# A change to a kernel

A Trainium2 kernel in raw Bass. Each change is traced through the code before it is run; then its result is given, and at the end why.

## The inputs

From the reference program:

~~~python
kernel_name = 'mk_gnn_ffn_d2_gnn_r8_d787f3'
~~~

The reference program's inputs, by name, type and shape:

~~~text
x: float32 [6250, 256]
src: int32 [106250]
dst: int32 [106250]
edge_weight: float32 [106250]
L0_ffn_Wr: float32 [256, 8]
L0_ffn_br: float32 [8]
L0_ffn_ln_g: float32 [8, 256]
L0_ffn_ln_b: float32 [8, 256]
L0_ffn_W1: float32 [8, 256, 1024]
L0_ffn_b1: float32 [8, 1024]
L0_ffn_W2: float32 [8, 1024, 256]
L0_ffn_b2: float32 [8, 256]
L1_gnn_W1: float32 [256, 256]
L1_gnn_b1: float32 [256]
L1_gnn_W2: float32 [256, 256]
L1_gnn_b2: float32 [256]
L1_gnn_gamma: float32 [256]
L1_gnn_beta: float32 [256]
L1_ffn_attention_mask: float32 [8, 1, 1, 512]
L1_ffn_wr: float32 [256, 1]
L1_ffn_br: float32 [1]
L1_ffn_w1: float32 [256, 1024]
L1_ffn_b1: float32 [1024]
L1_ffn_w2: float32 [1024, 256]
L1_ffn_b2: float32 [256]
~~~

## The kernel

This version passes the check below. Parts that the changes do not touch are left out, as marked.

~~~python
# ... lines 1 to 3 stand in the diff
P = 128
ALU = mybir.AluOpType
ACT = mybir.ActivationFunctionType
F32 = mybir.dt.float32
BF16 = mybir.dt.bfloat16
I32 = mybir.dt.int32
I16 = mybir.dt.int16
AX = mybir.AxisListType
FAR = 1.0e6
# ... lines 13 to 16 left out
        self.engine, self.sem, self.n, self.loop, self.k = engine, sem, 0, None, 0
# ... lines 18 to 29 left out
        _, _, per = self.loop
# ... lines 31 to 33 left out
def gnn_program(nc, x, src, dst, edge_weight, Wr, br, ln_g, ln_b, W1, b1, W2, b2,
                gW1, gb1, gW2, gb2, gamma, beta, fwr, fbr, fw1, fb1, fw2, fb2, out):
    N, D = x.shape
    E = src.shape[0]
    NE, H = W1.shape[0], W1.shape[2]
    T = -(-N // P)
    LAST = N - (T - 1) * P
    KC = D // P
    HC = H // P
# ... lines 43 to 49 left out
    NIT = -(-NI // P)
# ... lines 51 to 55 left out
    EP = 125
# ... lines 57 to 70 left out
    CH = 7
    NCH = T // CH
    assert CH * NCH == T
    PP = 2 * P
    NT = 2 * ((2 * N - NE) // PP + NE)
# ... lines 76 to 82 stand in the diff
        def sem(name):
            return ctx.enter_context(nc.semaphore(name))
        def dram(name, shape, dt=F32):
            return nc.dram_tensor(name, shape, dt).ap()
        raw = dram("edges_as_given", [NBLK, 3, P], I32)
        rec = dram("edge_blocks", [NBLK, 3, P], I32)
# ... lines 89 to 91 left out
        x2_t = dram("residual_rows", [FPAD, D])
# ... lines 93 to 97 left out
        reg_a = sb("reg_a", [P, NE * KC * H])
        reg_b = sb("reg_b", [P, NE * HC * D])
# ... lines 100 to 108 left out
        WRS = sb("wrs", [P, KC, NE])
# ... lines 110 to 112 left out
        etab = sb("etab", [1, NT + 4], I32)
        slot_t = sb("slot_t", [P, 3 * (NT + 2)])
        XACCf = reg_a[:, 0:T * (D + 1)]
        XACC = XACCf.rearrange("p (t d) -> p t d", d=D + 1)
        X = XACC[:, :, 0:D]
        W1B = [reg_a[:, k * KC * H:(k + 1) * KC * H].rearrange("p (c h) -> p c h", c=KC) for k in range(2)]
# ... lines 119 to 122 left out
        w2s = reg_b[:, :].rearrange("p (e c d) -> p e c d", e=NE, c=HC)
        w2ff = reg_b[:, :]
        recs = reg_b[:, T * D:T * D + NIT * 3 * P].bitcast(I32).rearrange("p (k a j) -> p k a j", k=NIT, a=3)
# ... lines 126 to 131 left out
        SRCI = tables[:, 2 * NIP:3 * NIP].bitcast(I32)
# ... lines 133 to 137 left out
        fw1s = tables[:, 0:KC * H].rearrange("p (c h) -> p c h", c=KC)
        fw2s = tables[:, KC * H:KC * H + HC * D].rearrange("p (c d) -> p c d", c=HC)
# ... lines 140 to 142 left out
        def carve(start, *sizes):
            views, at = [], start
            for n in sizes:
                views.append(work[:, at:at + n])
                at += n
            assert at <= WORK
            return views
        DSTR, SRCR, DSTF, HIB, CMPD, CMPS, PADM, PADR = carve(0, EC + 2, EC, EC + 2, EC, EC // 2, EC // 2, W, 3 * P)
        DSTR, SRCR, PADR = DSTR.bitcast(I32), SRCR.bitcast(I32), PADR.bitcast(I32)
# ... lines 152 to 156 left out
        assert T * (D + 1) + (OHR + 8) * P <= NE * KC * H and OHR % 4 == 0 and NI % 4 == 0
        G, BOH8 = carve(0, UM * W, 2 * 246)
# ... lines 159 to 162 left out
        BOH8 = [b_[:, 1:10, :] for b_ in BOHP]
# ... lines 164 to 173 left out
        assert 24 * P + NIT * P // 2 <= NE * KC * H - T * (D + 1) and 24 * P + 8 * T <= NE * KC * H - T * (D + 1)
# ... lines 175 to 178 left out
        BLKF, BLKT = reg_b[0:1, at:at + NIP], reg_b[0:1, at + NIP:at + 2 * NIP].bitcast(I32)
        assert at + 2 * NIP <= NE * HC * D
# ... lines 181 to 183 left out
        SROW = ta[:, 8 * P:8 * P + NIT * P].bitcast(I32).rearrange("p (k j) -> p k j", j=P)
        SROWF = ta[:, 0:NIT * P].rearrange("p (k j) -> p k j", j=P)
        BSRC = tables[:, 3 * NIP:4 * NIP].bitcast(I32)
# ... lines 187 to 191 left out
        assert T * D + 3 * QW <= NE * HC * D and QW <= NE * D
        XR, XT, ZB = carve(0, 2 * CH * D, 2 * D, 2 * D)
        XR = XR.rearrange("p (s t d) -> p s t d", s=2, d=D)
        XT = XT.rearrange("p (s c n) -> p s c n", s=2, c=KC)
        ZB = ZB.rearrange("p (s d) -> p s d", s=2)
        TE = T * NE
        LG, PR, EQ, OHB, TOT, INC, TI = carve(0, TE, TE, TE, 2 * TE, 2 * TE, 2 * TE, 4 * T)
        A_OH = work[:, 0:8 * P]
        at = 9 * TE + 4 * T
        B_OH, C_OH = work[:, at:at + 16 * NT], work[:, at + 16 * NT:at + 24 * NT]
        assert 8 * P <= 3 * TE and at + 24 * NT <= WORK
# ... lines 203 to 205 left out
        INV = dict(moe=0, ffn=2 * T)
        IDT = INC[:, TE:TE + T]
        GT = INC[:, TE + T:TE + 3 * T].rearrange("p (s t) -> p s t", s=2)
        PR3, EQ3, LG3 = (a_.rearrange("p (t e) -> p t e", e=NE) for a_ in (PR, EQ, LG))
        OH1, OH2 = (OHB[:, k * TE:(k + 1) * TE].rearrange("p (t e) -> p t e", e=NE) for k in range(2))
# ... lines 211 to 221 stand in the diff
        GB2X = tb[:, (KC + 7) * D:(KC + 8) * D + 1]
        GW2X = tb[:, (KC + 8) * D + 1:(KC + 8) * D + 1 + KC * (D + 1)].rearrange("p (c d) -> p c d", c=KC)
        assert T * (D + 1) + (KC + 8) * D + 1 + KC * (D + 1) <= NE * HC * D
        FBR = BRB[:, NE:NE + 1]
        gate_t, gidx_t, sidx_t = (slot_t[:, k * (NT + 2):(k + 1) * (NT + 2)] for k in range(3))
        gidx_t, sidx_t = gidx_t.bitcast(I32), sidx_t.bitcast(I32)
# ... lines 228 to 232 left out
        PIDX = sm(32).bitcast(I32)
        POS, JUNK = sm(8), sm(64)
        CNT = sm(104)
        FIXS = sm(52)
        START1, START2, BASE, DELTA = (sm(T + 1) for _ in range(4))
        SEL = sm(8 * (MIX1 - MIX0))
        J14 = sm(NIT)
        ZERO = sm(2 * NT)
# ... lines 241 to 244 left out
        EPSC, EPSC2, ZEROC, PCOL = sm(1), sm(1), sm(1), sm(1)
        VAR2, RS1 = sm(T), sm(T)
        SGN = sm(T - 1)
        J7 = sm(NIT)
        ST, STI, BLF, ENF, NB49, INCL, OFF, KK, DK, TJ = (sm(T + 1) for _ in range(10))
        BSEL, KSL, ATB, ATK, ATC = (sm(NIT) for _ in range(5))
        BLKI = sm(NIT).bitcast(I32)
# ... lines 252 to 262 stand in the diff
        DISORDER = sm(1).bitcast(I32)
        assert taken[0] <= SMALL, taken[0]
        ps = [ctx.enter_context(nc.psum_tensor(f"bank{k}", [P, 512], F32)) for k in range(8)]
        sems = {}
        def z(name):
            if name not in sems:
                sems[name] = ctx.enter_context(nc.semaphore(name))
            return sems[name]
        def nodes(a, c, n=CH):
            return a[c * CH * P:(c * CH + n) * P, :].rearrange("(t p) d -> p t d", p=P)
        def row1(a, n):
            return a.rearrange("(a n) -> a n", a=1).to_broadcast([P, n])
# ... lines 275 to 282 left out
        NORMS = dict(ln0=("a", 0), ln1=("a", 1), ln3=("a", 2), ln5=("a", 3), ln4=("b", 0))
        def norms(tag, what, c=0):
            which, before = NORMS[tag]
            return z(f"norm_{what}_{which}"), c + before * NCH
# ... lines 287 to 290 left out
        def rows_out(k, before, n=None):
            each = (NCH + 1 - k) // 2
            return z(f"rows_out{k}"), 16 * (before * each + (each if n is None else n))
# ... lines 294 to 330 left out
        assert NFT * P <= N
        SEARCH = [(28, 3), (25, 3), (22, 3), (19, 3), (16, 3), (13, 3), (10, 3), (7, 3), (4, 3), (1, 3), (0, 1)]
        MOE = dict(tag="moe", tiles=NT, tiles_before=0, bias=4 * NE, gelu=ACT.Gelu, table=xn2_t, target=x2_t)
        FFN = dict(tag="ffn", tiles=NFT, tiles_before=NT, bias=4 * NE + NE * HC, gelu=ACT.Gelu_apprx_tanh, table=xn4_t, target=out)
        TILES_BEFORE = dict(rt=0, c1=T, c2=2 * T)
        CONV = dict(p1=0, p2=1)
# ... lines 337 to 345 left out
        def per_node(a_, n=NE):
            return a_.rearrange("p (t o) -> p t o", o=1).to_broadcast([P, a_.shape[1], n])
        def per_column(a_, n):
            return a_.rearrange("p (o d) -> p o d", o=1).to_broadcast([P, n, a_.shape[1]])
# ... lines 350 to 363 left out
        def _(sp):
# ... lines 365 to 370 left out
            for c in range(NCH):
                n = CH - (c == NCH - 1)
                sp.dma_start(X[:, c * CH:c * CH + n, :], nodes(x, c, n)).then_inc(z(f"x_in{c}"), 16)
            sp.dma_start(X[0:LAST, T - 1, :], x[(T - 1) * P:N, :]).then_inc(z(f"x_in{NCH - 1}"), 16)
            full = (NBLK - 1) * P
            for a, arr in enumerate((dst, src, edge_weight.bitcast(I32))):
# ... lines 377 to 415 left out
            for c in range(NCH + 3):
                if c < NCH:
                    sp.wait_ge(z("s_add"), NPR)
                    sp.dma_start(nodes(x2_t, c), X[:, c * CH:(c + 1) * CH, :]).then_inc(z("x1_out"), 16)
                if c >= 3:
# ... lines 421 to 427 stand in the diff
            for k in range(2):
                sp.wait_ge(*rows_out(k, 0))
            for e in range(NE):
                sp.dma_start(w2s[:, e, :, :], W2[e].rearrange("(c p) d -> p c d", p=P)).then_inc(z("w2_in"), 16)
            sp.wait_ge(z("experts_set"), 1)
            for j in range(NT // 2):
                e = expert(SP_, j)
                if j >= 2:
                    sp.wait_ge(z("net_mm1"), (j - 1) * HC)
                sp.dma_start(W1B[j % 2], W1[bass.ds(e, 1), :, :].rearrange("o (c p) h -> p (o c) h", p=P)
                             ).then_inc(z(f"w1_in{j % 2}"), 16)
            for k in range(2):
                sp.wait_ge(z(f"net_added{k}"), 16 * (NT // 2))
            for c in range(NCH):
                sp.dma_start(X[:, c * CH:(c + 1) * CH, :], nodes(x2_t, c)).then_inc(z(f"x_in{c}"), 16)
# ... lines 443 to 465 left out
            relays("p2")
# ... lines 467 to 469 left out
            for c in range(NCH):
# ... lines 471 to 474 left out
                sp.dma_start(nodes(out, c, n), X[:, c * CH:c * CH + n, :]).then_inc(z("sum_out"), 16)
            sp.dma_start(out[(T - 1) * P:N, :], X[0:LAST, T - 1, :]).then_inc(z("sum_out"), 16)
# ... lines 477 to 480 left out
            for k in range(2):
                sp.wait_ge(z(f"net_added{k}"), 16 * ((NT + NFT) // 2))
        @block.gpsimd
        def _(pool):
# ... lines 485 to 489 left out
            g.iota(PCOL, [[0, 1]], base=0, channel_multiplier=1, **ok).then_inc(z("const"), 1)
# ... lines 491 to 499 left out
            with pool.If(disorder(POOL_) > 0):
# ... lines 501 to 503 left out
                with pool.Fori(0, NBLK) as b_:
                    pool.dma_start(EDGE[:, :], raw[bass.ds(b_, 1), :, :].rearrange("b a j -> j (b a)"),
                                   allow_slow_non_contiguous=True).then_inc(z("fix_in"), 16)
                    pool.wait_ge(z("fix_idx"), b_ + 1)
# ... lines 508 to 515 left out
                    pool.wait_ge(z("fix_in"), b_ * 64 + 80)
# ... lines 517 to 532 left out
            def network(tag, tiles, tiles_before, table, target, **_):
                pairs, before = tiles // 2, tiles_before // 2
                def gather(j):
                    if j:
                        pool.wait_ge(z("net_tr"), j + before)
                    for h in range(2):
                        g.indirect_dma_start(GX[:, h, :], None, table,
                                             bass.IndirectOffsetOnAxis(ap=gidx_t[:, 2 * j + h:2 * j + h + 1], axis=0)
                                             ).then_inc(z(f"net_in{h}"), 16)
# ... lines 542 to 552 stand in the diff
                for j in range(pairs):
                    if j + 3 < pairs:
                        gather(j + 3)
                    scatter(j)
            def gathers(tag, table):
                for b_ in range(NBLK):
                    u = b_ % UC
                    if b_ >= UC and b_ % 4 == 0:
                        pool.wait_ge(z(f"{tag}_free"), b_ - UC + 4)
                    g.indirect_dma_start(GC[:, u, 0:D], None, table,
                                         bass.IndirectOffsetOnAxis(ap=BSRC[:, b_:b_ + 1], axis=0)
                                         ).then_inc(z(f"conv_in{u // 4}"), 16)
            pool.wait_ge(z("s_add"), NPR)
            pool.wait_ge(z("x1_out"), 16 * (NCH + 1))
            for k in range(2):
                pool.wait_ge(*rows_out(k, 0))
# ... lines 569 to 575 stand in the diff
            pool.wait_ge(z("bsrc_set"), 1)
            gathers("p1", conv1_t)
            for k in range(2):
                pool.wait_ge(*rows_out(k, 2))
            gathers("p2", conv2_t)
# ... lines 581 to 584 left out
        def _(act):
# ... lines 586 to 600 left out
            for c in range(NCH + 1):
                if c < NCH:
                    ln_std("ln0", c)
                if c >= 1:
                    ln_apply("ln0", c - 1, lambda i: X[:, (c - 1) * CH + i, :], lambda i: XN[:, (c - 1) * CH + i, :])
            act.wait_ge(z("edges_f"), 1)
            act.wait_ge(z("small_set"), 1)
            for b in range(B_ACT, T):
                astep(a.activation(CMPS[0:EP, :], HIS[0:EP, :], ACT.Sign, bias=SGN[0:EP, b - 1:b], scale=-1.0,
                                   accum_out=CNT[0:EP, 52 + b:53 + b]))
# ... lines 611 to 620 left out
            for q in range(EARLY, NQ):
                if by_act(q):
                    k, user = q // 2 % 2, hots_user(q)
                    act.wait_ge(z("s_rel"), q + 1)
                    for b_ in range(4):
                        ins = a.activation(DISTA[:, k, b_, :], IOTA[:], ACT.Abs, bias=relative(q)[:, b_:b_ + 1],
# ... lines 627 to 636 left out
            def scale_onehots(tag, tiles, steps):
                for n in range(steps):
                    t = n % T
                    act.wait_ge(z("inv_oh"), INV[tag] + n + 1)
                    a.activation(B_OH[:, n % 8, 0:tiles], C_OH[:, n % 8, 0:tiles], ACT.Copy, scale=IDT[:, t:t + 1]
                                 ).then_inc(z(f"{tag}_scaled"), 1)
            def network(tag, tiles, tiles_before, bias, gelu, **_):
                pairs, before = tiles // 2, tiles_before // 2
                act.wait_ge(z("slots"), 1 + (tag == "ffn"))
# ... lines 646 to 652 stand in the diff
                        a.activation(HT[j % 2][:, k, :], ps[1 + k // 2][:, k % 2 * PP:(k % 2 + 1) * PP], gelu,
                                     bias=PT[:, bass.ds(col, 1)]).then_inc(z("net_gelu"), 1)
            def evacuate(tag, t):
                act.wait_ge(z("tile_tr"), t + 1 + TILES_BEFORE[tag])
# ... lines 657 to 660 left out
            for c in range(NCH + 1):
                if c < NCH:
                    ln_std("ln1", c, 0, True)
                if c >= 1:
                    ln_apply("ln1", c - 1, lambda i: X[:, (c - 1) * CH + i, :], lambda i: ACC[:, (c - 1) * CH + i, 0:D], 0,
# ... lines 666 to 672 left out
            scale_onehots("moe", NT, 2 * T)
            network(**MOE)
            for c in range(NCH + 1):
                if c < NCH:
                    ln_std("ln3", c)
                if c >= 1:
                    if c >= 3:
                        act.wait_ge(*rows_out((c - 1) % 2, 1, (c - 1) // 2))
                    ln_apply("ln3", c - 1, lambda i: X[:, (c - 1) * CH + i, :], lambda i: XR[:, (c - 1) % 2, i, :])
# ... lines 682 to 699 left out
            inv_root("di", RM)
# ... lines 701 to 710 left out
            target_hots("p2")
# ... lines 712 to 717 left out
            def normed4(t):
                act.wait_ge(*norms("ln4", "scale", t // CH + 1))
                row = a.activation(ACC[:, t, 0:D], X[:, t, :], ACT.Identity, bias=NB[:, 1, t:t + 1], scale=RS[:, 1, t:t + 1])
                ins = a.activation(X[:, t, :], X[:, t, :], ACT.Identity, bias=NB[:, 1, t:t + 1], scale=RS1[:, t:t + 1])
# ... lines 722 to 742 left out
        def _(v):
# ... lines 744 to 758 left out
            def ln_scale(tag, c, s=0, extra=None, twice=False, plus_one=None):
                w_ = slice(c * CH, (c + 1) * CH)
# ... lines 761 to 773 left out
                v.scalar_tensor_tensor(n, MV[:, s, w_, 0], -1.0, r, ALU.mult, ALU.mult).then_inc(norms(tag, "scale")[0], 1)
# ... lines 775 to 806 left out
            for b in range(1, T):
                step(v.tensor_scalar(CMPD[0:EP, :], HID[0:EP, :], float(b), None, ALU.is_lt, ALU.add,
                                     accum_out=CNT[0:EP, b:b + 1]))
            step(v.scalar_tensor_tensor(CMPD[0:EP, :], DSTF[0:EP, 0:EC], 0.0, DSTF[0:EP, 1:EC + 1], ALU.add, ALU.is_gt,
                                        accum_out=CNT[0:EP, 50:51]))
            v.engine_nop().then_inc(z("counted"), 1)
            for b in range(1, B_ACT):
                step(v.tensor_scalar(CMPD[0:EP, :], HIS[0:EP, :], float(b), None, ALU.is_lt, ALU.add,
                                     accum_out=CNT[0:EP, 52 + b:53 + b]))
            v.engine_nop().then_inc(z("counted"), 1)
            def attributes(st, nblk, j_of, groups, pair):
# ... lines 818 to 840 left out
                for k in range(groups):
                    v.tensor_scalar(JUNK[:, 0:T - 1], OFF[:, 1:T], j_of[:, k:k + 1], None, ALU.is_le, ALU.add,
                                    accum_out=BSEL[:, k:k + 1])
# ... lines 844 to 846 left out
                w_ = slice(0, groups)
# ... lines 848 to 876 left out
            with v.If(disorder(DVE_) > 0):
                fix = Chain(v, z("fix_step"))
                with v.Fori(0, NBLK) as b_:
                    fix.enter(b_, 0, 12)
                    v.wait_ge(z("fix_in"), b_ * 64 + 32)
                    v.wait_ge(z("fix_rank"), b_ * 2 + 1)
# ... lines 883 to 886 left out
                    v.wait_ge(z("fix_rank"), b_ * 2 + 2)
                    fix(v.scalar_tensor_tensor(JUNK[:, 0:T], ps[5][:, 0:T], 1.0, BOH[:, 0:T], ALU.mult, ALU.mult,
                                                accum_out=EF[:, 1:2]))
# ... lines 890 to 894 left out
                    v.wait_ge(z("fix_count"), b_ + 1)
# ... lines 896 to 904 left out
            row_out(lambda o_, i_: v.tensor_scalar(o_, i_, float(D), None, ALU.mult).then_inc(z("row_used"), 1),
# ... lines 906 to 956 left out
            def in_columns(a_, n):
                return a_.rearrange("p (j o) -> p j o", o=1).to_broadcast([P, a_.shape[1], n])
# ... lines 959 to 996 left out
            def pair_tables():
# ... lines 998 to 1002 left out
                for k in range(0, NIT, 3):
                    w_ = min(3, NIT - k)
# ... lines 1005 to 1009 left out
                    if k == 3:
                        at = 8 * MIX0 - 3 * P
                        step(v.tensor_scalar(SEL, bank[:, at:at + 8 * (MIX1 - MIX0)], float(NBA), None, ALU.is_ge))
# ... lines 1013 to 1016 left out
                step(v.scalar_tensor_tensor(BLKF[:, 0:NI], BLKT[:, 0:NI], -float(UC), BLKF[:, 0:NI], ALU.mult, ALU.add))
                step(v.tensor_scalar(ROW_C, BLKF[:, 0:NI], float(D + 1), None, ALU.mult))
                step(v.tensor_scalar(ENDS[:, 0:P], IOTA[:], 4.0, 3.0, ALU.mult, ALU.add))
                step(v.tensor_scalar(ENDS[:, P:NB4], IOTA[:, 0:NB4 - P], 4.0, 4.0 * P + 3.0, ALU.mult, ALU.add))
                v.tensor_tensor(CMPB, in_columns(ATK[:, 0:NIT], NB4), per_column(ENDS, NIT), ALU.is_le
                                ).then_inc(z("pair_diag"), 1)
                yield True
# ... lines 1024 to 1026 left out
                for part, (st, nblk, q0) in enumerate(((START1, NBA, 0), (START2, NBB, QUADS[0]))):
                    groups, n = GROUPS[part], 2 * QUADS[part]
                    for _ in attributes(st, nblk, J14, groups, True):
                        yield False
                    if part:
                        step(v.tensor_scalar(ATK[:, 0:groups], ATK[:, 0:groups], float(BASE2 // P), None, ALU.add))
                    w_ = slice(2 * q0, 2 * q0 + n)
                    for attr, to, scale in ((ATB, ROW_SA[:, w_], float(D + 1)), (ATK, ROW_SB[:, w_], 1.0),
                                            (ATC, CSP[:, w_], 1.0)):
                        diagonal(attr[:, 0:groups])
                        yield True
# ... lines 1038 to 1041 left out
            def s_relative(q):
                v.wait_ge(*landings(q))
                v.tensor_tensor(relative(q).rearrange("p (k s) -> p k s", s=2),
                                QG[landing(q)][:, :, D + 1].rearrange("p (k s) -> p k s", s=2),
                                in_columns(CSP[:, 2 * q:2 * q + 2], 2), ALU.subtract).then_inc(z("s_rel"), 1)
            def s_onehots(q):
# ... lines 1048 to 1051 left out
                v.tensor_tensor(hots(q), per_column(IOTA[:], 4),
                                in_columns(relative(q), P), ALU.is_equal).then_inc(z("s_oh"), 1)
# ... lines 1054 to 1104 left out
            def invert(tag, tiles, steps, value):
                low, high = (HILO[:, k, :, :].rearrange("p s t -> p (s t)") for k in (1, 0))
                for n in range(0, steps, 4):
# ... lines 1108 to 1110 left out
                    v.tensor_tensor(C_OH[:, k:k + m, 0:tiles], per_column(IOTA[:, 0:tiles], m), in_columns(high[:, n:n + m], tiles),
                                    ALU.is_equal).then_inc(z("inv_oh"), m)
                    v.tensor_tensor(A_OH[:, k:k + m, :], per_column(IOTA[:], m), in_columns(low[:, n:n + m], P), ALU.is_equal)
                    v.wait_ge(z("inv_oh"), INV[tag] + n + m)
                    v.tensor_tensor(B_OH[:, k:k + m, tiles:2 * tiles], C_OH[:, k:k + m, 0:tiles], in_columns(value[:, n:n + m], tiles),
                                    ALU.mult).then_inc(z("inv_gate"), m)
                v.wait_ge(z(f"{tag}_inv"), steps + 1)
# ... lines 1118 to 1124 stand in the diff
                v.engine_nop().then_inc(z("slots"), 1)
            def places(pos, n):
                step(v.tensor_copy(TII[:, 0, 0:n, :], pos[:, 0:n, :]))
                step(v.tensor_scalar(TII[:, 1, 0:n, :], TII[:, 0, 0:n, :], P - 1, None, ALU.bitwise_and))
                step(v.tensor_scalar(TII[:, 0, 0:n, :], TII[:, 0, 0:n, :], 7, None, ALU.arith_shift_right))
                step(v.tensor_copy(HILO[:, :, 0:n, :], TII[:, :, 0:n, :]))
            def network(tag, tiles, tiles_before, **_):
                pairs, before = tiles // 2, tiles_before // 2
                experts = tag == "moe"
                def normed(j, e):
                    v.wait_ge(z("net_tr"), j + 1 + before)
                    if j:
                        v.wait_ge(z("net_mm1"), (j + before) * HC)
                    if experts:
                        for c in range(KC):
                            ins = v.tensor_scalar(XE[:, c, :], ps[0][:, c * PP:(c + 1) * PP],
                                                  PT[:, bass.ds(e * KC + c, 1)],
                                                  PT[:, bass.ds(e * KC + (NE * KC + c), 1)], ALU.mult, ALU.add)
                    else:
# ... lines 1144 to 1160 stand in the diff
                        es[j] = expert(DVE_, j) if experts else None
                        normed(j, es[j])
                    if j >= 2:
                        result(j - 2, es.pop(j - 2))
            def score_parts():
                v.wait_ge(z("beta_in"), T)
                step(v.tensor_tensor(GFB, GAMB, FWRB, ALU.mult))
                yield
                for c in range(KC):
                    step(v.scalar_tensor_tensor(DUMP, GW2X[:, c, 0:D], 1.0, GFB, ALU.mult, ALU.mult,
                                                accum_out=GW2X[:, c, D:D + 1]))
                    yield
                step(v.scalar_tensor_tensor(DUMP, GB2X[:, 0:D], 1.0, GFB, ALU.mult, ALU.mult, accum_out=GB2X[:, D:D + 1]))
                v.engine_nop().then_inc(z("column_set"), 1)
                yield
                for total, row in ((MINUS_G, GFB), (MINUS_F, FWRB)):
                    step(v.tensor_reduce(total, row, AX.X, ALU.add))
                    step(v.tensor_scalar(total, total, -1.0, None, ALU.mult))
                    yield
# ... lines 1180 to 1185 stand in the diff
                    if i % 4 == 0:
                        offs = table_offsets(DVE_, ROW_D[:, i:i + 4], (T - 1) * (D + 1))
                    v.wait_ge(z(f"{tag}_mm"), i + 1)
                    if i:
                        v.wait_ge(z("conv_add"), CONV[tag] * NI + i)
                    acc = ACCf[:, bass.ds(offs[i % 4], D + 1)]
                    v.tensor_tensor(acc, acc, ps[i % 8][:, 0:D + 1], ALU.add).then_inc(z("conv_add"), 1)
                    if side is not None and i % 8 == 6:
                        next(side, None)
# ... lines 1195 to 1198 left out
            for c in range(NCH + 1):
                if c < NCH:
                    ln_stats("ln1", c, lambda i: X[:, c * CH + i, :])
# ... lines 1202 to 1221 left out
            step(v.tensor_tensor(LG3, l3, per_node(RS1), ALU.mult))
            step(v.tensor_tensor(LG3, LG3, per_column(BRB[:, 0:NE], T), ALU.add))
            step(v.tensor_reduce(RM, LG3, AX.X, ALU.max))
            step(v.tensor_tensor(LG3, LG3, per_node(RM), ALU.subtract))
# ... lines 1226 to 1231 stand in the diff
            step(v.tensor_reduce(RM, PR3, AX.X, ALU.add))
            step(v.reciprocal(RM, RM))
            step(v.tensor_tensor(PR3, PR3, per_node(RM), ALU.mult))
            def largest(oh, m):
                step(v.tensor_reduce(m, PR3, AX.X, ALU.max))
                step(v.tensor_tensor(EQ3, PR3, per_node(m), ALU.is_equal))
                step(v.tensor_tensor(EQ3, EQ3, per_column(DESC, T), ALU.mult))
                step(v.tensor_reduce(RM, EQ3, AX.X, ALU.max))
                step(v.tensor_tensor(oh, EQ3, per_node(RM), ALU.is_equal))
# ... lines 1241 to 1243 left out
            step(v.tensor_tensor(RM, GT[:, 0, :], GT[:, 1, :], ALU.add))
            step(v.reciprocal(RM, RM))
            for k, oh in enumerate((OH1, OH2)):
                step(v.tensor_tensor(GT[:, k, :], GT[:, k, :], RM, ALU.mult))
                step(v.tensor_tensor(oh, oh, per_node(VAL), ALU.mult))
# ... lines 1249 to 1252 left out
            step(v.memset(EQ, 1.0))
            step(v.tensor_tensor_scan(INC[:, 0:TE], EQ, EXC, 0.0, ALU.mult, ALU.add))
            step(v.tensor_tensor(EXC, INC[:, 0:TE], EXC, ALU.subtract))
            end, start = INC[:, 0:TE].rearrange(et, e=NE)[:, :, T - 1], EXC.rearrange(et, e=NE)[:, :, 0]
            step(v.tensor_tensor(TLN, end, start, ALU.subtract))
            step(v.tensor_scalar(TLN, TLN, float(PP - 1), None, ALU.add))
# ... lines 1259 to 1262 left out
            step(v.tensor_tensor(TOFF, TOFF, TLN, ALU.subtract))
            step(v.scalar_tensor_tensor(PB, TOFF, float(PP), start, ALU.mult, ALU.subtract))
            r3 = ps[0][:, 0:TE].rearrange("p (t e) -> p t e", e=NE)
            step(v.tensor_tensor(PA, r3, EXC.rearrange("p (e t) -> p t e", e=NE), ALU.add))
            step(v.tensor_tensor(PA, PA, per_column(PB, T), ALU.add))
            for k, oh in enumerate((OH1, OH2)):
                step(v.tensor_tensor(oh, oh, PA, ALU.mult))
                step(v.tensor_reduce(PK[:, k, :], oh, AX.X, ALU.add))
            step(v.tensor_scalar(RM, VAL, -FAR, FAR, ALU.mult, ALU.add))
            for k in range(2):
                step(v.tensor_tensor(PK[:, k, :], PK[:, k, :], RM, ALU.add))
            step(v.tensor_scalar(IDT, IOTA[:, 0:T], float(P), PCOL, ALU.mult, ALU.add))
            step(v.tensor_scalar(IDT, IDT, 1.0, None, ALU.add))
            places(PK, 2)
            ef = work[:, 0:NT // 2]
            step(v.tensor_scalar(ef, IOTA[:, 0:NT // 2], TOFF[:, 1:2], None, ALU.is_ge))
            for e in range(2, NE):
                step(v.scalar_tensor_tensor(ef, IOTA[:, 0:NT // 2], TOFF[:, e:e + 1], ef, ALU.is_ge, ALU.add))
            step(v.tensor_copy(etab[0:1, 0:NT // 2], ef[0:1, :]))
            v.engine_nop().then_inc(z("experts_set"), 1)
            invert("moe", NT, 2 * T, GT.rearrange("p s t -> p (s t)"))
            v.wait_ge(z("b2_in"), 16)
            network(**MOE)
            for c in range(NCH + 1):
                if c < NCH:
                    v.wait_ge(z(f"x_in{c}"), 16 * (2 + (c == NCH - 1)))
                    ln_stats("ln3", c, lambda i: X[:, c * CH + i, :])
# ... lines 1290 to 1296 left out
            item_sums("p1")
            v.wait_ge(z("conv_add"), NI)
            step(v.tensor_scalar(RM, ACC[:, :, D], 1.0, None, ALU.max))
            inv_root("di", DI, RM)
# ... lines 1301 to 1305 left out
            for t in range(T):
                if t >= 2:
                    v.wait_ge(z("relu1"), t - 1)
                product("c1", D, t, ZB[:, t % 2, :], GB1B).then_inc(z("lin1"), 1)
                v.tensor_tensor(X[:, t, :], X[:, t, :], BETB, ALU.add).then_inc(z("beta_in"), 1)
            v.memset(ACCf, 0.0).then_inc(z("acc_zero"), 1)
            for k in range(2):
# ... lines 1313 to 1319 stand in the diff
                v.wait_ge(*norms("ln5", "norm", c + 1))
                step(v.tensor_tensor(ACC[:, w_, 0:D], ACC[:, w_, 0:D], per_column(GAMB, CH), ALU.mult))
            for t in range((NCH + 2) * CH + 1):
# ... lines 1323 to 1333 left out
                if 0 <= c4 < NCH:
                    w_ = slice(c4 * CH, (c4 + 1) * CH)
                    if at == 3:
                        residual(c4)
                    if at == 4:
                        step(v.tensor_tensor(X[:, w_, :], X[:, w_, :], ACC[:, w_, 0:D], ALU.add))
                    if at == 5:
                        ln_stats("ln4", c4, lambda i: X[:, c4 * CH + i, :], 1)
                if t == (NCH + 1) * CH:
# ... lines 1343 to 1345 left out
                    step(v.tensor_tensor(WV, T1, WV, ALU.add))
            step(v.scalar_tensor_tensor(T1, MV[:, 1, :, 0], MINUS_F, WV, ALU.mult, ALU.add))
            step(v.tensor_tensor(T1, T1, RS[:, 1, :], ALU.mult))
            step(v.tensor_scalar(WV, T1, FBR, None, ALU.add))
            ROUND = [0]
            def counted(ins, n=1):
                ins.then_inc(z("cnt_set"), 1)
                ROUND[0] += 1
                v.wait_ge(z("cnt_sum"), ROUND[0])
                return ps[1][:, 0:n]
            def count(scores, bound, op):
                return counted(v.scalar_tensor_tensor(T1, scores, bound, VAL, op, ALU.mult, accum_out=CNTS[:, 0:1]))
            THR, SIGN, KTH, NEED = (SC[:, k:k + 1] for k in range(2, 6))
            CAND, KEEP = SC[:, 6:13], SC[:, 13:20]
            total = count(WV, ZEROC, ALU.is_ge)
# ... lines 1361 to 1378 stand in the diff
                step(v.tensor_tensor(THR, THR, SC[:, 20:21], ALU.max))
            step(v.tensor_scalar(THR, THR, SIGN, None, ALU.mult))
            total = count(WV, THR, ALU.is_gt)
            step(v.tensor_scalar(NEED, total, -1.0, float(KSEL), ALU.mult, ALU.add))
            step(v.scalar_tensor_tensor(EQ[:, 0:T], WV, THR, VAL, ALU.is_equal, ALU.mult))
            def prefix(n):
# ... lines 1385 to 1388 left out
                step(v.tensor_tensor(EXC[:, 0:T], INC[:, 0:T], EXC[:, 0:T], ALU.subtract))
# ... lines 1390 to 1392 left out
            step(v.scalar_tensor_tensor(RM, r, NEED, EQ[:, 0:T], ALU.is_lt, ALU.mult))
            step(v.scalar_tensor_tensor(T1, WV, THR, VAL, ALU.is_gt, ALU.mult))
            step(v.tensor_tensor(EQ[:, 0:T], RM, T1, ALU.add))
            r = prefix(2)
            step(v.tensor_scalar(IDT, IOTA[:, 0:T], float(P), PCOL, ALU.mult, ALU.add))
            step(v.scalar_tensor_tensor(RM, IDT, float(KSEL), r, ALU.add, ALU.subtract))
            step(v.tensor_tensor(T1, r, RM, ALU.subtract))
            step(v.tensor_tensor(T1, T1, EQ[:, 0:T], ALU.mult))
            step(v.tensor_tensor(T1, T1, RM, ALU.add))
            step(v.tensor_scalar(RM, VAL, -FAR, FAR, ALU.mult, ALU.add))
            step(v.tensor_tensor(PK[:, 0, :], T1, RM, ALU.add))
            step(v.tensor_tensor(WV, WV, EQ[:, 0:T], ALU.mult))
            step(v.tensor_scalar(IDT, IDT, 1.0, None, ALU.add))
            places(PK, 1)
            invert("ffn", NFT, T, WV)
# ... lines 1408 to 1410 left out
        def _(pe):
            def totals(c, at, tag):
                if tag == "d":
                    pe.wait_ge(z("counted"), 1)
                else:
                    pe.wait_ge(z("counted"), 2)
                    pe.wait_ge(z("a_step"), T - B_ACT)
                    pe.matmul(ps[0][:, 104:156], ONES[0:64, :], CNT[0:64, at:at + 52], start=True, stop=True)
                pe.matmul(ps[0][:, at:at + 52], ONES[:], CNT[:, at:at + 52], start=True, stop=True
# ... lines 1420 to 1436 left out
            with pe.If(disorder(PE_) > 0):
                pe.matmul(ps[5][:, 0:T], ONES[0:1, :], ST[0:1, 0:T], start=True, stop=False, skip_group_check=True
                          ).then_inc(z("fix_rank"), 1)
                with pe.Fori(0, NBLK) as b_:
                    pe.wait_ge(z("fix_tile"), b_ + 1)
                    pe.matmul(ps[5][:, 0:T], TRIB[:, 0, :], BOH[:, 0:T], start=False, stop=False,
                              skip_group_check=True).then_inc(z("fix_rank"), 1)
                    pe.wait_ge(z("fix_src"), b_ + 1)
                    pe.matmul(ps[6][:, 0:52], ONES[:], FIXS, start=False, stop=False, skip_group_check=True
                              ).then_inc(z("fix_count"), 1)
                    pe.wait_ge(z("fix_idx"), b_ + 1)
# ... lines 1448 to 1482 left out
            def sorted_sum(q):
                pe.wait_ge(*hots_made(q))
                pe.wait_ge(*landings(q))
                for pr in (2 * q, 2 * q + 1):
                    before = bank_user(pr)
                    if before is not None:
                        pe.wait_ge(z("s_add"), before + 1)
                    for k in range(2):
                        b_ = 2 * (pr % 2) + k
                        pe.matmul(ps[sum_bank(pr)][:, 0:D + 1], hots(q)[:, b_, :], QG[landing(q)][:, b_, 0:D + 1],
# ... lines 1493 to 1521 left out
            def tile_products(tag, t, width, rhs, bank, at, between=None):
                def transposes(t_):
                    if t_ >= 2:
                        pe.wait_ge(z("tile_xt"), t_ - 1 + TILES_BEFORE[tag])
                    for c in range(KC):
# ... lines 1527 to 1535 left out
                for c in range(KC):
                    ins = pe.matmul(ps[bank][:, at:at + width], XT[:, t % 2, c, :], rhs(c), start=(c == 0),
                                    stop=(c == KC - 1))
                ins.then_inc(z("tile_mm"), 1)
            def network(tag, tiles, tiles_before, **_):
                pairs, before = tiles // 2, tiles_before // 2
                experts = tag == "moe"
                def transposes(j):
                    for h in range(2):
                        pe.wait_ge(z(f"net_in{h}"), 16 * (j + 1 + before))
                    if j:
                        pe.wait_ge(z("net_xe"), j + before)
                    for h in range(2):
                        for c in range(KC):
                            ins = pe.transpose(ps[0][:, c * PP + h * P:c * PP + (h + 1) * P],
                                               GX[:, h, c * P:(c + 1) * P], IDENT[:])
                    ins.then_inc(z("net_tr"), 1)
                def product1(j):
                    pe.wait_ge(z("net_xe"), j + 1 + before)
                    if experts:
                        pe.wait_ge(z(f"w1_in{j % 2}"), 16 * (j // 2 + 1))
                    for k in range(HC):
                        if j and k % 2 == 0:
                            pe.wait_ge(z("net_gelu"), (j - 1 + before) * HC + k + 2)
                        for c in range(KC):
                            w_ = (W1B[j % 2] if experts else fw1s)[:, c, k * P:(k + 1) * P]
                            ins = pe.matmul(ps[1 + k // 2][:, k % 2 * PP:(k % 2 + 1) * PP], w_, XE[:, c, :],
                                            start=(c == 0), stop=(c == KC - 1))
# ... lines 1564 to 1577 stand in the diff
                for j in range(pairs + 1):
                    if j < pairs:
                        es[j] = expert(PE_, j) if experts else None
                        product1(j)
# ... lines 1582 to 1585 left out
            def inversion(tag, tiles, steps):
                pe.matmul(ps[2][:, 0:2 * tiles], ONES[0:1, :], ZERO[0:1, 0:2 * tiles], start=True, stop=False,
                          skip_group_check=True).then_inc(z(f"{tag}_inv"), 1)
                for n in range(steps):
                    pe.wait_ge(z(f"{tag}_scaled"), n + 1)
                    pe.wait_ge(z("inv_gate"), INV[tag] + n + 1)
                    pe.matmul(ps[2][:, 0:2 * tiles], A_OH[:, n % 8, :], B_OH[:, n % 8, 0:2 * tiles], start=False,
# ... lines 1593 to 1626 left out
            inversion("moe", NT, 2 * T)
# ... lines 1628 to 1639 left out
            item_products("p2")
# ... lines 1641 to 1646 left out
            for n, (_, bits) in enumerate([(0, 1)] + SEARCH + [(0, 1)]):
                pe.wait_ge(z("cnt_set"), n + 1)
                w_ = (1 << bits) - 1
                pe.matmul(ps[1][:, 0:w_], ONES[:], CNTS[:, 0:w_], start=True, stop=True).then_inc(z("cnt_sum"), 1)
            for n in range(2):
                pe.wait_ge(z("mark_set"), n + 1)
                pe.matmul(ps[0][:, 0:T], TRI[:], EQ[:, 0:T], start=True, stop=True)
                pe.matmul(ps[1][:, 64:64 + T], ONES[:], EQ[:, 0:T], start=True, stop=True).then_inc(z("mark_rank"), 1)
# ... lines 1655 to 1660 left out
def kernel(**inputs):
    import numpy as _np
    import concourse.bacc as _bacc
    from concourse import mybir as _mybir
    from concourse.bass_utils import run_bass_kernel_spmd as _run
# ... lines 1666 to 1677 left out
~~~

## The check

Each version is built for the chip and then run in the instruction-level simulator with its race detector on. The run must end, and the outputs must be finite and agree with the reference within bounds. A version can fail by a data race, a semaphore race, a deadlock, NaN or inf, wrong values, a read of memory that it has not written, or a refusal by the build. The simulator fills memory that was never written with NaN and refuses most reads of bytes that still belong to an earlier tile. The race detector takes semaphore waits and drains, with what follows from them, as order. Queue order serves between TensorE's matmuls and transposes, except in the row-tile case below; on another engine it does not order a compute instruction's write after an earlier compute instruction's read, whatever the distance. It also counts as data races, when nothing orders them, two engines on one PSUM bank and 32-partition quadrant, reads included; two matmuls from different row tiles of one tiling mode into one bank and quadrant; and two Pool instructions in which different Q7 cores both read or both write the same 16 partitions, the cores being counted from each operand's start partition. A wait on an engine's compute instruction covers its earlier compute instructions. Most reads of SBUF or PSUM bytes last written under another tensor's name are refused, padding included.

## Change 1, to the kernel above

~~~diff
--- before.py
+++ after.py
@@ -1,3 +1,4 @@
+import itertools
 from contextlib import ExitStack
 import concourse.bass as bass
 from concourse import mybir
@@ -76,7 +77,7 @@
     KSEL = max(1, N // 2) - 1
     NF = -(-KSEL // P)
     FLAST = KSEL - (NF - 1) * P
-    FPAD = T * P + P
+    FPAD = T * P + 2 * P
     with ExitStack() as ctx:
         def sb(name, shape, dt=F32):
             return ctx.enter_context(nc.sbuf_tensor(name, shape, dt))
@@ -211,11 +212,11 @@
         EXC, PA = TOT[:, 0:TE], TOT[:, TE:2 * TE].rearrange("p (t e) -> p t e", e=NE)
         HILO = TI[:, 0:4 * T].rearrange("p (h s t) -> p h s t", h=2, s=2)
         TII = EQ[:, 0:4 * T].bitcast(I32).rearrange("p (h s t) -> p h s t", h=2, s=2)
-        HTB, GX, XE, YO, HS = carve(0, HC * PP, 2 * D, KC * PP, 2 * D, D)
+        HTB, GX, XE, YO, HS = carve(0, HC * PP, 2 * D, KC * PP, 4 * D, D)
         HT = [h_.rearrange("p (c n) -> p c n", c=HC) for h_ in (HTB, tables[:, 4096:4096 + HC * PP])]
         GX = GX.rearrange("p (h d) -> p h d", h=2)
         XE = XE.rearrange("p (c n) -> p c n", c=KC)
-        YO = YO.rearrange("p (h d) -> p h d", h=2)
+        YO = YO.rearrange("p (b h d) -> p b h d", b=2, h=2)
         tb = reg_b[:, T * (D + 1):]
         GW1 = tb[:, 0:KC * D].rearrange("p (c d) -> p c d", c=KC)
         GB1B, GAMB, BETB, FB2B, FWRB, GFB, DUMP = (tb[:, (KC + k) * D:(KC + k + 1) * D] for k in range(7))
@@ -252,11 +253,13 @@
         STI = STI.bitcast(I32)
         VAL = sm(T)
         WV = sm(T)
+        HITS = EQ[:, 0:7 * T].rearrange("p (k t) -> p k t", t=T)
         RM, PK = sm(T), sm(2 * T).rearrange("p (s t) -> p s t", s=2)
         DESC, TOFF, TLN, PB = (sm(NE) for _ in range(4))
         TLI = sm(NE).bitcast(I32)
         SC = sm(24)
         CNTS = sm(7)
+        BITS, SOME = CNT[:, 0:77].bitcast(I32).rearrange("p (r k) -> p r k", k=7), START1[:, 0:T]
         MINUS_G, MINUS_F = sm(1), sm(1)
         EDGE = sm(3).bitcast(I32)
         EF, EI = sm(4), sm(3).bitcast(I32)
@@ -421,7 +424,7 @@
                     sp.wait_ge(*norms("ln1", "norm", c - 2))
                     sp.dma_start(nodes(xn2_t, c - 3), ACC[:, (c - 3) * CH:(c - 2) * CH, 0:D]
                                  ).then_inc(z(f"rows_out{(c - 3) % 2}"), 16)
-            sp.dma_start(x2_t[T * P:FPAD, :], X[:, 0, :]).then_inc(z("x1_out"), 16)
+            sp.dma_start(x2_t[T * P:FPAD, :].rearrange("(k p) d -> p k d", p=P), X[:, 0:2, :]).then_inc(z("x1_out"), 16)
             sp.wait_ge(z("x1_out"), 16 * (NCH + 1))
             sp.wait_ge(*norms("ln1", "norm", NCH))
             sp.wait_ge(z("tile_mm"), T)
@@ -542,11 +545,12 @@
                 def scatter(j):
                     for h in range(2):
                         pool.wait_ge(z("net_out"), 2 * (j + before) + h + 1)
-                        if j or h:
-                            pool.wait_ge(z(f"net_added{1 - h}"), 16 * (j + before + h))
+                        if j and h == 0:
+                            for k in range(2):
+                                pool.wait_ge(z(f"net_added{k}"), 16 * (j + before))
                         g.indirect_dma_start(target, bass.IndirectOffsetOnAxis(
                             ap=sidx_t[:, 2 * j + h:2 * j + h + 1], axis=0),
-                            YO[:, h, :], None, compute_op=ALU.add).then_inc(z(f"net_added{h}"), 16)
+                            YO[:, j % 2, h, :], None, compute_op=ALU.add).then_inc(z(f"net_added{h}"), 16)
                 pool.wait_ge(z("slots"), 1 + (tag == "ffn"))
                 for j in range(min(3, pairs)):
                     gather(j)
@@ -569,7 +573,7 @@
             network(**MOE)
             for k in range(2):
                 pool.wait_ge(z(f"net_added{k}"), 16 * (NT // 2))
-            pool.wait_ge(z("net_mm2"), NT // 2)
+            pool.wait_ge(z("net_mm2"), NT)
             g.memset(ACCf, 0.0).then_inc(z("acc_zero"), 1)
             for k in range(2):
                 pool.wait_ge(*rows_out(k, 1))
@@ -646,7 +650,7 @@
                 for j in range(pairs):
                     e = expert(ACT_, j) if tag == "moe" else None
                     if j >= 2:
-                        act.wait_ge(z("net_mm2"), j - 1 + before)
+                        act.wait_ge(z("net_mm2"), 2 * (j - 1 + before))
                     for k in range(HC):
                         col = bias + k if e is None else e * HC + (bias + k)
                         act.wait_ge(z("net_mm1"), (j + before) * HC + k // 2 * 2 + 2)
@@ -1118,7 +1122,11 @@
                 r, free = A_OH.rearrange("p s n -> p (s n)")[:, 0:tiles], B_OH.rearrange("p s n -> p (s n)")[:, 0:tiles]
                 step(v.tensor_scalar(r, ps[2][:, 0:tiles], 1.0, 0.0, ALU.subtract, ALU.max))
                 step(v.tensor_copy(gidx_t[:, 0:tiles], r))
-                step(v.tensor_scalar(free, ps[2][:, 0:tiles], 0.0, SC[:, 0:1], ALU.is_equal, ALU.mult))
+                for h in range(2):
+                    ins = v.tensor_scalar(free.rearrange("p (j h) -> p j h", h=2)[:, :, h],
+                                          ps[2][:, 0:tiles].rearrange("p (j h) -> p j h", h=2)[:, :, h],
+                                          0.0, SC[:, h:h + 1], ALU.is_equal, ALU.mult)
+                step(ins)
                 step(v.scalar_tensor_tensor(r, ps[2][:, 0:tiles], -1.0, free, ALU.add, ALU.add))
                 step(v.tensor_copy(sidx_t[:, 0:tiles], r))
                 step(v.tensor_copy(gate_t[:, 0:tiles], ps[2][:, tiles:2 * tiles]))
@@ -1144,17 +1152,16 @@
                         ins = v.tensor_copy(XE.rearrange("p c n -> p (c n)"), ps[0][:, 0:KC * PP])
                     ins.then_inc(z("net_xe"), 1)
                 def result(j, e):
-                    v.wait_ge(z("net_mm2"), j + 1 + before)
-                    if j:
-                        for h in range(2):
-                            v.wait_ge(z(f"net_added{h}"), 16 * (j + before))
                     b_ = B2B[:, bass.ds(e * D, D)] if experts else FB2B
-                    v.tensor_tensor(YO, ps[5 + j % 2][:, :].rearrange("p (h d) -> p h d", h=2), per_column(b_, 2),
-                                    ALU.add).then_inc(z("net_y"), 1)
-                    v.wait_ge(z("net_y"), j + 1 + before)
                     for h in range(2):
-                        v.tensor_scalar(YO[:, h, :], YO[:, h, :], gate_t[:, 2 * j + h:2 * j + h + 1], None, ALU.mult
-                                        ).then_inc(z("net_out"), 1)
+                        n = 2 * (j + before) + h
+                        v.wait_ge(z("net_mm2"), n + 1)
+                        if j >= 2:
+                            v.wait_ge(z(f"net_added{h}"), 16 * (j - 1 + before))
+                        v.tensor_tensor(YO[:, j % 2, h, :], ps[5 + n % 3][:, 0:D], b_, ALU.add).then_inc(z("net_y"), 1)
+                        v.wait_ge(z("net_y"), n + 1)
+                        v.tensor_scalar(YO[:, j % 2, h, :], YO[:, j % 2, h, :], gate_t[:, 2 * j + h:2 * j + h + 1], None,
+                                        ALU.mult).then_inc(z("net_out"), 1)
                 es = {}
                 for j in range(pairs + 2):
                     if j < pairs:
@@ -1180,6 +1187,14 @@
                 for t in range(T):
                     step(v.scalar_tensor_tensor(DUMP, X[:, t, :], 1.0, FWRB, ALU.mult, ALU.mult, accum_out=WV[:, t:t + 1]))
                     yield
+            def search_parts():
+                for r, (low, bits) in enumerate(SEARCH):
+                    for k in range((1 << bits) - 1):
+                        ins = v.tensor_scalar(BITS[:, r, k:k + 1], ZEROC.bitcast(I32), (k + 1) << low, None, ALU.bitwise_or)
+                    step(ins)
+                    yield
+                step(v.tensor_scalar(SOME, VAL, 1.0, None, ALU.subtract))
+                yield
             def item_sums(tag, side=None):
                 v.memset(GC[:, :, D:D + 1], 1.0).then_inc(z("conv_one"), 1)
                 for i in range(NI):
@@ -1226,6 +1241,7 @@
             v.engine_nop().then_inc(z("logits_set"), 1)
             v.tensor_scalar(DESC, IOTA[:, 0:NE], -1.0, float(NE), ALU.mult, ALU.add)
             v.memset(VAL, 1.0)
+            v.tensor_scalar(SC[:, 1:2], PCOL, float(N + P + 1), None, ALU.add)
             step(v.tensor_scalar(SC[:, 0:1], PCOL, float(N + 1), None, ALU.add))
             step(v.tensor_scalar(VAL[:, T - 1:T], PCOL, float(LAST), None, ALU.is_lt))
             v.wait_ge(z("exp_set"), 1)
@@ -1313,7 +1329,7 @@
                 v.wait_ge(*rows_out(k, 2))
             v.wait_ge(z("acc_zero"), 2)
             v.engine_nop().then_inc(z("conv_ready"), 1)
-            item_sums("p2", score_parts())
+            item_sums("p2", itertools.chain(score_parts(), search_parts()))
             v.wait_ge(z("conv_add"), 2 * NI)
             def residual(c):
                 w_ = slice(c * CH, (c + 1) * CH)
@@ -1361,18 +1377,15 @@
             step(v.tensor_scalar(SIGN, total, float(KSEL), None, ALU.is_ge))
             step(v.tensor_scalar(KTH, SIGN, float(2 * KSEL - N - 1), float(N - KSEL + 1), ALU.mult, ALU.add))
             step(v.tensor_scalar(SIGN, SIGN, 2.0, -1.0, ALU.mult, ALU.add))
-            step(v.tensor_scalar(RM, WV, SIGN, None, ALU.mult))
+            step(v.scalar_tensor_tensor(RM, WV, SIGN, VAL, ALU.mult, ALU.mult))
+            step(v.tensor_tensor(RM, RM, SOME, ALU.add))
             step(v.memset(THR, 0.0))
-            for low, bits in SEARCH:
+            for r, (low, bits) in enumerate(SEARCH):
                 n = (1 << bits) - 1
-                for k in range(n):
-                    ins = v.tensor_scalar(CAND[:, k:k + 1].bitcast(I32), THR.bitcast(I32), (k + 1) << low, None,
-                                          ALU.bitwise_or)
-                step(ins)
-                for k in range(n):
-                    ins = v.scalar_tensor_tensor(EQ[:, T * k:T * k + T], RM, CAND[:, k:k + 1], VAL, ALU.is_ge,
-                                                 ALU.mult, accum_out=CNTS[:, k:k + 1])
-                total = counted(ins, n)
+                step(v.tensor_tensor(CAND[:, 0:n].bitcast(I32), BITS[:, r, 0:n], THR.bitcast(I32).to_broadcast([P, n]),
+                                     ALU.bitwise_or))
+                step(v.tensor_tensor(HITS[:, 0:n, :], per_column(RM, n), in_columns(CAND[:, 0:n], T), ALU.is_ge))
+                total = counted(v.tensor_reduce(CNTS[:, 0:n], HITS[:, 0:n, :], AX.X, ALU.add), n)
                 step(v.tensor_scalar(KEEP[:, 0:n], total, KTH, 3.0e38, ALU.is_ge, ALU.mult))
                 step(v.tensor_tensor(KEEP[:, 0:n], CAND[:, 0:n], KEEP[:, 0:n], ALU.min))
                 step(v.tensor_reduce(SC[:, 20:21], KEEP[:, 0:n], AX.X, ALU.max))
@@ -1564,14 +1577,15 @@
                         ins.then_inc(z("net_mm1"), 1)
                 def product2(j, e):
                     pe.wait_ge(z("net_gelu"), (j + 1 + before) * HC)
-                    if j >= 2:
-                        pe.wait_ge(z("net_y"), j - 1 + before)
                     for h in range(2):
+                        n = 2 * (j + before) + h
+                        if n >= 3:
+                            pe.wait_ge(z("net_y"), n - 2)
                         for k in range(HC):
                             w_ = w2ff[:, bass.ds(e * (HC * D) + k * D, D)] if experts else fw2s[:, k, :]
-                            ins = pe.matmul(ps[5 + j % 2][:, h * D:(h + 1) * D], HT[j % 2][:, k, h * P:(h + 1) * P], w_,
+                            ins = pe.matmul(ps[5 + n % 3][:, 0:D], HT[j % 2][:, k, h * P:(h + 1) * P], w_,
                                             start=(k == 0), stop=(k == HC - 1))
-                    ins.then_inc(z("net_mm2"), 1)
+                        ins.then_inc(z("net_mm2"), 1)
                 pe.wait_ge(z("slots"), 1 + (not experts))
                 es = {}
                 transposes(0)
~~~

### Trace

1. Hunks in order.
- `itertools` is imported. FPAD grows by 128 rows (`x2_t`). YO becomes `[2 buffers, 2 halves, D]` and HS moves.
- HITS views EQ, BITS views CNT[0:77], SOME views START1.
- SP's pad-row store covers 256 rows from X[:, 0:2, :].
- Pool's scatter waits change, and its `net_mm2` wait becomes NT. ACT's `net_mm2` wait doubles.
- The free-slot index uses SC[:, h]. `result` goes per half, over banks 5 to 7.
- `search_parts` is new, SC[:, 1] is written, and the side generator is chained.
- The search loop is rewritten. `product2` goes per half.

2. Sizes. The old `ps[5 + j % 2][:, :]` split into (h d) gives D=256, KC=2. `tables[:, 4096:...]` beside `fw1s`/`fw2s` suggests H=1024, HC=8. The carve sums to 2048+512+512+1024+256=4352 words. XR, XT and ZB already carve 3584+512+512=4608 words, so it fits.

3. Who else owns YO's new half, words 3584 to 4095? TI and the start of B_OH lie there. `result(1)` writes it after `slots`, which DVE increments behind steps that follow the wait `{tag}_inv` >= steps+1, so PE has read B_OH. ACT's writes there precede `{tag}_scaled`, which PE waited for. XT overlaps later, but X is reloaded only after SP's waits on both `net_added`, and the ln3 work follows. No stale owner remains. HS has no printed user.

4. Pad rows. A free slot has ps=0, so r = -1 + SC[:, h]: row N+p for h=0, N+128+p for h=1. The largest is N+255, below T*P+256=FPAD. The store `x2_t[T*P:FPAD]` as (k p) d gives [128, 2, 256], matching X[:, 0:2, :]; it is still one DMA, so `16 * (NCH + 1)` holds. SC[:, 1:2] is written before the stepped SC[:, 0:1]; printed search names start at column 2, so it survives to the FFN.

5. Can the two halves of one pair add to the same row? The Trainium skill's DMA page says accumulating DMAs beside another access of the same bytes lose writes, so the removed wait between h=0 and h=1 matters. In the MoE, `TLN + (PP-1)` and `TOFF * PP` align each expert to 256 slots, so both halves belong to one expert, and a node appears once per expert. Pads differ by 128 rows. In the FFN, the slots are a permutation of nodes, and `assert NFT * P <= N` leaves no free slot. Disjoint rows in all cases. Across pairs, `if j and h == 0` waits for both semaphores at 16*(j+before), so pair j-1 has landed before pair j starts. At FFN j=0 the MoE scatters were waited for by Pool after `network(**MOE)`.

6. Counts of `net_added`. `result(j)`, j>=2, waits for 16*(j-1+before). For j=2 in the MoE that is 16, the landing of scatter 0, which read YO buffer 0. Scatter 1 on the same semaphore is issued only after it reached 16, so no increment of a later DMA can fill the count. For j=55, say, the wait is 864 = 54 scatters, the last being 53, the same buffer. FFN j=0 and 1 have no wait, but the X reload is behind every MoE scatter.

7. PSUM banks. n=0,1,2,3 go to banks 5,6,7,5. At n=3 PE waits `net_y` >= 1, the increment of the add that read n=0. The gate multiply reads YO and the gate, not the bank. DVE reads bank n after `net_mm2` >= n+1, incremented by that half's last matmul. The other network banks are 0 to 4, and neighbouring halves never share a bank. FFN's first n is NT, its wait NT-2 already met.

8. Bank 7 is new to the network. Could an old reader still be active when n=2 writes? DVE's readers precede `slots`, which PE waits for. ACT's earlier reads precede its `{tag}_scaled` increments, on which `inversion` waits. After the MoE, the item products of p1 depend on gathered rows that follow DVE's ln3 work. Covered.

9. Other waits. ACT at j>=2 waits 2*(j-1+before): at j=2 that is 2, both halves of pair 0, the last user of HT[0]. Pool waits NT, the full total of two per pair over NT/2 pairs. Any `net_mm2` or `net_y` user in left-out lines cannot be judged; the SP work after the MoE stands behind both `net_added` waits.

10. Deadlock? PE's iteration j runs product1(j), then product2(j-1), whose h=1 half needs the y of n-3=2j-4, pair j-2 half 0. DVE produces it in `result(j-2)`, after `normed(j)`, which needs transposes(j) and product1(j-1), both earlier on PE. `result(j-2)` needs scatter(j-4), whose gather condition is transposes(j-2), also past. At j=pairs, DVE runs `result(pairs-2)` with no `normed`. It drains.

11. Operand checks in `result`: out [P, D], one PSUM input and one SBUF input, then an in-place multiply after `net_y` >= n+1. The free-index ops read stride-2 PSUM and write SBUF; NT is even by its formula. NFT's definition is left out, but `tiles // 2` pairs and `(NT + NFT) // 2` need it even.

12. Does `search_parts` finish inside `item_sums`? score_parts yields 1+KC+1+2+T; `T * NE` inside one bank and 52-wide counts suggest T=49, giving 55. Search adds 11+1, total 67. `next(side)` runs once per 8 items. ENDS needs NB4 > 128, taken as over 512 blocks; with 48 or so splits NI is above 560, giving at least 70 calls, and the name J7 for `sm(NIT)` points at NI above 768, at least 96. All parts run, whatever lines 1195 to 1198 hold.

13. BITS: 11 rounds of 7 is 77 words of 104. Round 10 writes and reads column 0 only. CNT was last read in printed code by `totals`, long before; START1 by `attributes` for the pair tables. Both views are of their own tensor. Later readers in left-out lines cannot be excluded.

14. Search arithmetic. RM = WV*SIGN*VAL + (VAL-1): valid nodes keep their value, padding becomes -1, and every CAND is above 0, so the removed VAL factor is replaced. OR of BITS and THR equals the old immediate OR. HITS [P, n, T], `per_column(RM, n)` and `in_columns(CAND, T)` agree; reduction over X gives [P, n]. HITS needs 7T of EQ, as the old slices did. `counted` waits on PE before CNTS or HITS is rewritten.

15. Weighing: no fault found. The riskiest new access is the pair of accumulating scatters in flight together; the `SC[:, h:h + 1]` pads and the 256-slot expert alignment close it unless the detector takes an indirect target whole. Hidden users of CNT, START1 or `net_mm2` are a smaller risk. The forecast is a pass.

Verdict before the run: it passes the check (chance of passing: 82 in 100).

### Result

The version passed the check.

## Why change 1 passed

A near version failed with a data race:

~~~text
RaceCondition: Single-core race (core 0)
READ(residual_rows) without proper synchronization with prior op WRITE(residual_rows) that updates net_added0 to 336, but this READ only waited on net_added0 >= 320. Both are SDMA packets (numbered per (queue, engine) ring, over the whole run, in the order their producers registered them): prior is packet #975 on SWDGE queue 0 (qPoolDynamic) engine 0; current is packet #976 on SWDGE queue 0 (qPoolDynamic) engine 0: same ring (engine 0), but no packet from #975 up to (not including) #976 carries DMB, and a bit on the later packet itself orders nothing before it. Remedy: DMB on the earlier packe [cut]
[cut]
~~~

From that version to this one (the hunks that bear on the fault; one other is left out):

~~~diff
--- before.py
+++ after.py
@@ -78,5 +78,5 @@
     NF = -(-KSEL // P)
     FLAST = KSEL - (NF - 1) * P
-    FPAD = T * P + P
+    FPAD = T * P + 2 * P
     with ExitStack() as ctx:
         def sb(name, shape, dt=F32):
@@ -425,5 +425,5 @@
                     sp.dma_start(nodes(xn2_t, c - 3), ACC[:, (c - 3) * CH:(c - 2) * CH, 0:D]
                                  ).then_inc(z(f"rows_out{(c - 3) % 2}"), 16)
-            sp.dma_start(x2_t[T * P:FPAD, :], X[:, 0, :]).then_inc(z("x1_out"), 16)
+            sp.dma_start(x2_t[T * P:FPAD, :].rearrange("(k p) d -> p k d", p=P), X[:, 0:2, :]).then_inc(z("x1_out"), 16)
             sp.wait_ge(z("x1_out"), 16 * (NCH + 1))
             sp.wait_ge(*norms("ln1", "norm", NCH))
@@ -1123,5 +1123,9 @@
                 step(v.tensor_scalar(r, ps[2][:, 0:tiles], 1.0, 0.0, ALU.subtract, ALU.max))
                 step(v.tensor_copy(gidx_t[:, 0:tiles], r))
-                step(v.tensor_scalar(free, ps[2][:, 0:tiles], 0.0, SC[:, 0:1], ALU.is_equal, ALU.mult))
+                for h in range(2):
+                    ins = v.tensor_scalar(free.rearrange("p (j h) -> p j h", h=2)[:, :, h],
+                                          ps[2][:, 0:tiles].rearrange("p (j h) -> p j h", h=2)[:, :, h],
+                                          0.0, SC[:, h:h + 1], ALU.is_equal, ALU.mult)
+                step(ins)
                 step(v.scalar_tensor_tensor(r, ps[2][:, 0:tiles], -1.0, free, ALU.add, ALU.add))
                 step(v.tensor_copy(sidx_t[:, 0:tiles], r))
@@ -1238,4 +1242,5 @@
             v.tensor_scalar(DESC, IOTA[:, 0:NE], -1.0, float(NE), ALU.mult, ALU.add)
             v.memset(VAL, 1.0)
+            v.tensor_scalar(SC[:, 1:2], PCOL, float(N + P + 1), None, ALU.add)
             step(v.tensor_scalar(SC[:, 0:1], PCOL, float(N + 1), None, ALU.add))
             step(v.tensor_scalar(VAL[:, T - 1:T], PCOL, float(LAST), None, ALU.is_lt))
~~~

The change drops the wait between a pair's two accumulating scatters, so it holds only if the halves name disjoint rows. `TLN` rounds each expert up to 256 slots, so the real rows of a pair belong to one expert. Free slots are the weak place: a pair filled below 128 slots leaves both halves free on the same partitions.

`0.0, SC[:, h:h + 1], ALU.is_equal, ALU.mult`, followed by the -1, sends h=0 to row N+p and h=1 to N+128+p. The last row, N+255, stays below the enlarged FPAD. The pad store covers the rows of both blocks from T*P on; any rows from N to T*P - 1 come from the node stores.

The near version uses `SC[:, 0:1]` for both halves, so both accumulate into row N+p of `residual_rows`. It already has the wait between pairs for the MoE. Its message fits: 336 is 16*21, the h=0 scatter of j=20; 320 is 16*20, the wait before that pair. The unsynchronised READ is then likely the accumulate read of h=1 at j=20.

The deciding rule is in the message and on the DMA page: an accumulate reads its destination and writes it later, one ring does not order a later read or write after an earlier write, and a wait for the full completion count does.

On a chip. No chip run of this version is shown, and a pass in the simulator leaves that open.

The trace in hindsight. The forecast was right. Step 5 decided it, on step 4's row numbers: "Pads differ by 128 rows" is exactly what the near version lacks. The pass settles step 15's doubt that the detector might take an indirect target whole, and the doubts about left-out users of CNT, START1 and `net_mm2`. Guesses remain in step 12, where the block count and NIT are inferred from `NB4 - P` and the name J7. Step 10's order of `product2` after `product1`, and NFT being even in step 11, rest on left-out lines. D, H and T in steps 2 and 12 are inferred from slices.

To carry over. When a wait between two accumulating indirect DMAs is removed, check that their row sets are disjoint, the dummy rows for empty slots included, and that the padded target and its initialising store cover every dummy row.
